# A change to a kernel

A Trainium2 kernel in raw Bass. Each change is traced through the code before it is run; then its result is given, and at the end why.

## The inputs

From the reference program:

~~~python
kernel_name = 'mk_dlrm_tower_d1_rec_r8_f29b60'
~~~

The reference program's inputs, by name, type and shape:

~~~text
r_dense_features: float32 [2048, 128]
ids: int32 [2048, 26]
tbl_0: float32 [1000, 128]
tbl_1: float32 [125000, 128]
tbl_2: float32 [12500, 128]
tbl_3: float32 [1250, 128]
tbl_4: float32 [12500, 128]
tbl_5: float32 [1000, 128]
tbl_6: float32 [1250, 128]
tbl_7: float32 [1000, 128]
tbl_8: float32 [1000, 128]
tbl_9: float32 [1000, 128]
tbl_10: float32 [12500, 128]
tbl_11: float32 [1000, 128]
tbl_12: float32 [1250, 128]
tbl_13: float32 [1250, 128]
tbl_14: float32 [1250, 128]
tbl_15: float32 [1000, 128]
tbl_16: float32 [1000, 128]
tbl_17: float32 [12500, 128]
tbl_18: float32 [1250, 128]
tbl_19: float32 [1250, 128]
tbl_20: float32 [1000, 128]
tbl_21: float32 [1000, 128]
tbl_22: float32 [1250, 128]
tbl_23: float32 [1000, 128]
tbl_24: float32 [1250, 128]
tbl_25: float32 [12500, 128]
W_top1: float32 [607, 512]
b_top1: float32 [512]
W_top2: float32 [512, 256]
b_top2: float32 [256]
W_top3: float32 [256, 1]
~~~

## The kernel

This version passes the check below.

~~~python
from contextlib import ExitStack
import numpy as np
import concourse.bass as bass
from concourse import mybir
F32 = mybir.dt.float32
F32R = mybir.dt.float32r
F16 = mybir.dt.float16
I32 = mybir.dt.int32
ALU = mybir.AluOpType
ACT = mybir.ActivationFunctionType
P = 128
TABLES = 26
N = TABLES + 1
B = 2048
HOT_ROWS = 1000
HOT = 9
ROWS = [1000, 125000, 12500, 1250, 12500, 1000, 1250, 1000, 1000, 1000, 12500, 1000, 1250, 1250, 1250, 1000, 1000,
        12500, 1250, 1250, 1000, 1000, 1250, 1000, 1250, 12500]
HOT_TABLES = [f for f in range(TABLES) if ROWS[f] == HOT_ROWS][:HOT]
GATHERED_TABLES = [f for f in range(TABLES) if f not in HOT_TABLES]
GATHERED = len(GATHERED_TABLES)
FEATURES = [0] + [1 + f for f in GATHERED_TABLES + HOT_TABLES]
HOT_FEATURE = 1 + GATHERED
HOT_P = 125
HOT_STEPS = HOT_ROWS // HOT_P
HOT_CUT = 112
TILE_COUNT = B // P
GROUP = 256
GROUPS = B // GROUP
TILES = GROUP // P
EMBED_SLOTS = 2 * TILES
SLOT_PLACES = N // HOT_STEPS
RAW_PLACES = TILES * SLOT_PLACES + 1
RING = 2
PAIR = 2
PAIR_ROWS = HOT * GROUPS // PAIR
HALF = N // 2
UNITS = HALF + 1
CHUNKS = 3
UNIT_P = UNITS * N // CHUNKS
H1, H2 = 512, 256
H1_CHUNKS, H2_CHUNKS = H1 // P, H2 // P
BLOCK = 4
TILE_BLOCKS = P // BLOCK
GROUP_BLOCKS = GROUP // BLOCK
ROUND_BLOCKS = 16
TILE_ROUNDS = TILE_BLOCKS // ROUND_BLOCKS
ROUNDS = TILES * TILE_ROUNDS
PER_BANK = 4
TILE_BANKS = -(-GATHERED // PER_BANK)
TRANSPOSE_USES = TILES * TILE_BANKS
EVEN_BANKS, ODD_BANKS = -(-TILE_BANKS // 2), TILE_BANKS // 2
SCRATCH = 4096
FIRST_IDS = 2 * TILES
MLP_USES = H1_CHUNKS + H2_CHUNKS + 1
STEPS = [
    "G0 Q0 H0 Q1 S0 M0 H1 G1 H2 W0 M1 Q2 W1 M2 H3 W2 Q3 Q4 W3 M3 D0".split(),
    "G0 Q0 H4 W4 M4 E0 Q1 H5 W5 G1 H6 Q2 M5 Q3 Q4 H7 H8 M6".split(),
]
LAST_STEPS = [
    "G0 Q0 S0 M0 Q1 G1 M1 M2 Q2 M3 D0 M4 Q3 M5 M6 Q4".split(),
    "G0 G1".split(),
]
FIRST_STEPS = "H0 Q0 H1 Q1 H2 H3 Q2 H4 H5 Q3 H6 H7 Q4 E0 H8".split()
def dlrm_tower(nc, dense_t, ids, hot_ids, row_numbers, tables, w1_dense, w1_again, w1_units, b1, w2, b2, w3, identity, late_rows, bounce, y):
    ctx = ExitStack()
    with ctx:
        def sb(name, shape, dtype):
            return ctx.enter_context(nc.sbuf_tensor(name, shape, dtype))
        def ps(name, shape):
            return ctx.enter_context(nc.psum_tensor(name, shape, F32))
        def sem(name):
            return ctx.enter_context(nc.semaphore(name))
        identity_sb = sb("identity_sb", [P, P], F32)
        late_sb = sb("late_sb", [P, HALF], I32)
        w1d_hi = sb("w1d_hi", [P, H1], F32R)
        w1d_lo = sb("w1d_lo", [P, H1], F32R)
        w1u_hi = sb("w1u_hi", [UNIT_P, CHUNKS, H1], F32R)
        w1u_lo = sb("w1u_lo", [UNIT_P, CHUNKS, H1], F32R)
        w2_hi = sb("w2_hi", [P, H1_CHUNKS, H2], F32R)
        w2_lo = sb("w2_lo", [P, H1_CHUNKS, H2], F32R)
        w3_sb = sb("w3_sb", [P, H2_CHUNKS], F32)
        b1_sb = sb("b1_sb", [P, H1_CHUNKS], F32)
        b2_sb = sb("b2_sb", [P, H2_CHUNKS], F32)
        ids_sb = sb("ids_sb", [P, TILE_COUNT, TABLES], I32)
        rows = sb("rows", [P, TILES, GATHERED, P], F32)
        dense_sb = sb("dense_sb", [P, 2, GROUP], F32)
        hot_ids_sb = sb("hot_ids_sb", [PAIR_ROWS, PAIR * GROUP], F16)
        selector = sb("selector", [PAIR_ROWS, PAIR_ROWS], F16)
        row_numbers_sb = sb("row_numbers_sb", [HOT_P, HOT_STEPS], F32)
        table_hi = sb("table_hi", [HOT_P, HOT, HOT_STEPS, P], F32R)
        table_lo = sb("table_lo", [HOT_P, HOT, HOT_STEPS, P], F32R)
        one_hot = sb("one_hot", [HOT_P, RING, HOT_STEPS, GROUP], F32R)
        embed_t = sb("embed_t", [P, EMBED_SLOTS, P, N], F32)
        units = sb("units", [P, 2, UNITS, GROUP_BLOCKS], F32)
        packed_hi = sb("packed_hi", [UNIT_P, BLOCK, CHUNKS, GROUP_BLOCKS], F32R)
        packed_lo = sb("packed_lo", [UNIT_P, BLOCK, CHUNKS, GROUP_BLOCKS], F32R)
        dense_hi = sb("dense_hi", [P, BLOCK, GROUP_BLOCKS], F32R)
        dense_lo = sb("dense_lo", [P, BLOCK, GROUP_BLOCKS], F32R)
        hidden1_hi = sb("hidden1_hi", [P, H1_CHUNKS, GROUP], F32R)
        hidden1_lo = sb("hidden1_lo", [P, H1_CHUNKS, GROUP], F32R)
        scratch = sb("scratch", [P, 4, GROUP], F32)
        hidden2_first = sb("hidden2_first", [P, GROUP], F32)
        y_sb = sb("y_sb", [P, TILE_COUNT], F32)
        def by_chunk(at):
            return at.rearrange("p (s c q) -> p s c q", s=BLOCK, c=CHUNKS)
        packed_raw = by_chunk(scratch[0:UNIT_P, 0:CHUNKS, :].rearrange("p c b -> p (c b)"))
        hidden1_raw = scratch[:, 0:2, :]
        last_packed_raw = by_chunk(rows[0:UNIT_P, 0, 0:2 * CHUNKS, :].rearrange("p c d -> p (c d)"))
        y_rows = scratch[0:TILE_COUNT, 0, 0:P]
        hidden2 = [hidden2_first[:, :], scratch[:, CHUNKS, :]]
        spare = [embed_t[0:HOT_P, slot].rearrange("p b f -> p (b f)") for slot in range(TILES, EMBED_SLOTS)]
        places = [x[:, at * HOT_STEPS * P:(at + 1) * HOT_STEPS * P] for x in spare for at in range(SLOT_PLACES)]
        places.append(scratch[0:HOT_P, :, :].rearrange("p c b -> p (c b)"))
        raw_tables = [places[k % RAW_PLACES].rearrange("p (j d) -> p j d", d=P) for k in range(HOT)]
        landing = [scratch[:, 0:2, :].rearrange("p c b -> p (c b)"), scratch[:, 2:4, :].rearrange("p c b -> p (c b)"),
                   units[:, 1].rearrange("p k q -> p (k q)")[:, 0:H1]]
        w1d_sb, w1a_sb = landing[0], landing[1]
        transpose_ps = ps("transpose_ps", [P, 2, PER_BANK, P])
        gram_ps = ps("gram_ps", [P, 2, 512])
        hot_ids_ps = ps("hot_ids_ps", [P, 512])
        hot_ps = ps("hot_ps", [P, 512])
        mlp_ps = ps("mlp_ps", [P, 2, 512])
        weights_loaded = sem("weights_loaded")
        pieces_loaded = sem("pieces_loaded")
        const_loaded = sem("const_loaded")
        late_loaded = sem("late_loaded")
        ids_loaded = [sem("first_ids_loaded"), sem("other_ids_loaded")]
        gathered = [[sem(f"gathered{i}_{u}") for u in range(TILE_BANKS)] for i in range(TILES)]
        dense_loaded = sem("dense_loaded")
        dense_placed = sem("dense_placed")
        raw_loaded = [sem(f"raw_loaded{k}") for k in range(HOT)]
        hi_split = sem("hi_split")
        lo_split = sem("lo_split")
        hot_ids_loaded = sem("hot_ids_loaded")
        selector_ready = sem("selector_ready")
        hot_ids_ready = sem("hot_ids_ready")
        one_hot_ready = sem("one_hot_ready")
        hot_ready = sem("hot_ready")
        hot_copied = sem("hot_copied")
        banks_zeroed = sem("banks_zeroed")
        weights_hi = sem("weights_hi")
        weights_lo = sem("weights_lo")
        w1_summed = sem("w1_summed")
        transposed = sem("transposed")
        even_copied = sem("even_copied")
        odd_copied = sem("odd_copied")
        gram_ready = sem("gram_ready")
        late_copied = sem("late_copied")
        early_copied = sem("early_copied")
        units_stored = sem("units_stored")
        units_packed = sem("units_packed")
        dense_split_hi = sem("dense_split_hi")
        dense_split_lo = sem("dense_split_lo")
        units_hi = sem("units_hi")
        units_lo = sem("units_lo")
        hidden1_split = sem("hidden1_split")
        mlp_ready = sem("mlp_ready")
        mlp_copied = sem("mlp_copied")
        y_stored = sem("y_stored")
        pieces = [(landing[c][0:UNIT_P], w1u_hi[:, c, :], w1u_lo[:, c, :]) for c in range(CHUNKS)]
        pieces.append((scratch[:, :, :], w2_hi[:, :, :], w2_lo[:, :, :]))
        pieces.append((w1d_sb, w1d_hi[:, :], w1d_lo[:, :]))
        def features(u):
            return range(1 + u * GATHERED // TILE_BANKS, 1 + (u + 1) * GATHERED // TILE_BANKS)
        def embed_slot(g, t2):
            return (TILES * g + t2) % EMBED_SLOTS
        def over_group(g, f):
            first = embed_slot(g, 0)
            return embed_t[:, first:first + TILES, :, f]
        def dense_group(g):
            return dense_sb[:, g % 2, :]
        def dense_columns(g):
            return dense_group(g).rearrange("p (q s) -> p s q", s=BLOCK)
        def gram_slot(i, first, last):
            return gram_ps[:, i % 2, 0:ROUND_BLOCKS * N].rearrange("p (q m) -> p q m", m=N)[:, :, first:last]
        def hot_bank(n):
            return hot_ps[:, 0:GROUP] if n % 2 == 0 else mlp_ps[:, 1, 0:GROUP]
        def bank_copies(tile, u):
            return tile * (EVEN_BANKS if u % 2 == 0 else ODD_BANKS) + u // 2 + 1
        def embed_source(t2, u):
            return transpose_ps[:, (t2 * TILE_BANKS + u) % 2, 0:len(features(u)), :]
        def embed_target(g, t2, u):
            f = features(u)
            return embed_t[:, embed_slot(g, t2), :, f[0]:f[-1] + 1].rearrange("p b n -> p n b")
        def unit_slot(buf, r, first, last):
            return units[:, buf, first:last, r * ROUND_BLOCKS:(r + 1) * ROUND_BLOCKS].rearrange("p k q -> p q k")
        block = ctx.enter_context(nc.Block())
        @block.sync
        def _(sp):
            def load_ids(part, tiles):
                sp.dma_start(ids_sb[:, tiles, :], ids[:, tiles, :]).then_inc(ids_loaded[part], 16)
            def load_dense(g):
                if g >= 2:
                    sp.wait_ge(dense_placed, g - 1)
                    sp.wait_ge(dense_split_lo, g - 1)
                sp.dma_start(dense_group(g), dense_t[:, g * GROUP:(g + 1) * GROUP]).then_inc(dense_loaded, 16)
            def load_hot_table(k):
                if k >= RAW_PLACES:
                    sp.wait_ge(lo_split, k - RAW_PLACES + 1)
                for p in (slice(0, HOT_CUT), slice(HOT_CUT, HOT_P)):
                    sp.dma_start(raw_tables[k][p],
                                 tables[HOT_TABLES[k]].rearrange("(p j) d -> p j d", p=HOT_P)[p]).then_inc(raw_loaded[k], 16)
            def pack(g, buf, landing):
                sp.wait_ge(early_copied, ROUNDS * (g + 1))
                sp.dma_start(bounce, units[:, buf].rearrange("p k q -> p (k q)")).then_inc(units_stored, 16)
                sp.wait_ge(units_stored, 16 * (g + 1))
                by_row = bounce.rearrange("(s n) x -> s (n x)", s=BLOCK)[:, 0:N * UNITS * GROUP_BLOCKS]
                sp.dma_start(landing.rearrange("p s c q -> p s (c q)"),
                             by_row.rearrange("s (p x) -> p s x", p=UNIT_P)).then_inc(units_packed, 16)
            load_ids(0, slice(0, FIRST_IDS))
            sp.dma_start(identity_sb[:, :], identity).then_inc(const_loaded, 16)
            sp.dma_start(row_numbers_sb[:, :], row_numbers).then_inc(const_loaded, 16)
            load_hot_table(0)
            load_hot_table(1)
            load_ids(1, slice(FIRST_IDS, TILE_COUNT))
            load_dense(0)
            sp.dma_start(late_sb[:, :], late_rows).then_inc(late_loaded, 16)
            for k in range(2, min(HOT, RAW_PLACES)):
                load_hot_table(k)
            sp.dma_start(b1_sb[:, :], b1).then_inc(weights_loaded, 16)
            sp.dma_start(b2_sb[:, :], b2).then_inc(weights_loaded, 16)
            sp.dma_start(w3_sb[:, :], w3).then_inc(weights_loaded, 16)
            for k in range(RAW_PLACES, HOT):
                load_hot_table(k)
            load_dense(1)
            sp.wait_ge(lo_split, HOT)
            for c in range(CHUNKS):
                sp.dma_start(pieces[c][0], w1_units.rearrange("(p c) h -> c p h", c=CHUNKS)[c]).then_inc(pieces_loaded, 16)
            sp.wait_ge(weights_lo, CHUNKS)
            sp.dma_start(scratch[:, :, :], w2.rearrange("(c p) h -> p c h", p=P)).then_inc(weights_loaded, 16)
            sp.wait_ge(weights_lo, CHUNKS + 1)
            sp.dma_start(w1d_sb, w1_dense).then_inc(weights_loaded, 16)
            sp.dma_start(w1a_sb, w1_again).then_inc(weights_loaded, 16)
            sp.wait_ge(weights_lo, len(pieces))
            for g in range(GROUPS - 1):
                if g + 2 < GROUPS:
                    load_dense(g + 2)
                pack(g, g % 2, packed_raw)
            sp.wait_ge(units_packed, 16 * (GROUPS - 1))
            pack(GROUPS - 1, 1, last_packed_raw)
            sp.wait_ge(mlp_copied, MLP_USES * GROUPS + 2)
            sp.dma_start(y.rearrange("(t p) c -> t (p c)", p=P), y_rows).then_inc(y_stored, 16)
            sp.wait_ge(y_stored, 16)
        @block.gpsimd
        def _(pool):
            def gather(tile):
                t2 = tile % TILES
                if tile == 0:
                    pool.wait_ge(ids_loaded[0], 16)
                elif tile == FIRST_IDS:
                    pool.wait_ge(ids_loaded[1], 16)
                for u in range(TILE_BANKS):
                    if tile >= TILES:
                        pool.wait_ge(transposed, TILE_BANKS * (tile - TILES) + u + 1)
                    for f in features(u):
                        table = GATHERED_TABLES[f - 1]
                        nc.gpsimd.indirect_dma_start(
                            rows[:, t2, f - 1, :], None, tables[table],
                            bass.IndirectOffsetOnAxis(ids_sb[:, tile, table:table + 1], 0)).then_inc(gathered[t2][u], 16)
            nc.gpsimd.dma_start(hot_ids_sb[:, :], hot_ids).then_inc(hot_ids_loaded, 16)
            for tile in range(TILE_COUNT):
                gather(tile)
        def next_tile(g, buf, t2):
            return (g, buf, 1) if t2 == 0 else (g + 1, 1 - buf, 0)
        @block.scalar
        def _(act):
            def embed_copy(g, buf, t2, u):
                act.wait_ge(transposed, TRANSPOSE_USES * g + t2 * TILE_BANKS + u + 1)
                nc.scalar.copy(embed_target(g, t2, u), embed_source(t2, u)).then_inc(even_copied, 1)
            def mlp_copy(g, buf, m):
                act.wait_ge(mlp_ready, MLP_USES * g + m + 1)
                src = mlp_ps[:, m % 2, 0:GROUP]
                if m < H1_CHUNKS:
                    if m >= 2:
                        act.wait_ge(hidden1_split, H1_CHUNKS * g + m - 1)
                    nc.scalar.activation(hidden1_raw[:, m % 2, :], src, ACT.Relu, bias=b1_sb[:, m:m + 1])
                    nc.scalar.activation(hidden1_hi[:, m, :], src, ACT.Relu, bias=b1_sb[:, m:m + 1]).then_inc(mlp_copied, 1)
                elif m < H1_CHUNKS + H2_CHUNKS:
                    c = m - H1_CHUNKS
                    nc.scalar.activation(hidden2[c].rearrange("p (q s) -> p s q", s=BLOCK),
                                         src.rearrange("p (s q) -> p s q", s=BLOCK),
                                         ACT.Relu, bias=b2_sb[:, c:c + 1]).then_inc(mlp_copied, 1)
                else:
                    nc.scalar.copy(y_sb[:, bass.ds(g * TILES, TILES)], src[:, 0:TILES]).then_inc(mlp_copied, 1)
            def dense_place(g):
                act.wait_ge(dense_loaded, 16 * (g + 1))
                if g >= 2:
                    act.wait_ge(gram_ready, ROUNDS * (g - 1))
                nc.scalar.copy(over_group(g, 0), dense_group(g).rearrange("p (t b) -> p t b", t=TILES)).then_inc(dense_placed, 1)
            def dense_upper(g):
                if g >= 1:
                    act.wait_ge(mlp_ready, MLP_USES * (g - 1) + H1_CHUNKS)
                nc.scalar.copy(dense_hi[:, :, :], dense_columns(g)).then_inc(dense_split_hi, 1)
            def units_upper(g, landing=packed_raw):
                act.wait_ge(units_packed, 16 * (g + 1))
                nc.scalar.copy(packed_hi[:, :, :, :], landing).then_inc(units_hi, 1)
            def late_columns(g, buf, r):
                act.wait_ge(gram_ready, ROUNDS * g + r + 1)
                nc.scalar.copy(unit_slot(buf, r, 0, UNITS), gram_slot(r, HALF, N)).then_inc(late_copied, 1)
            def hot_copy(g, k, buf):
                act.wait_ge(hot_ready, HOT * g + k + 1)
                out = over_group(g, HOT_FEATURE + k)
                nc.scalar.copy(out, hot_bank(k).rearrange("p (t b) -> p t b", t=TILES)).then_inc(hot_copied, 1)
            def group(g, buf, steps, mlp_before=True):
                for t2 in range(TILES):
                    for step, n in [(x[0], int(x[1:])) for x in steps[t2]]:
                        if step == "G":
                            late_columns(g, buf, t2 * TILE_ROUNDS + n)
                        elif step == "Q" and n % 2 == 0:
                            embed_copy(*next_tile(g, buf, t2), n)
                        elif step == "H":
                            hot_copy(g + 1, n, 1 - buf)
                        elif step == "E":
                            dense_place(g + 1)
                        elif step == "D":
                            dense_upper(g)
                        elif step == "S" and mlp_before:
                            units_upper(g - 1)
                        elif step == "M" and mlp_before:
                            mlp_copy(g - 1, 1 - buf, n)
                        elif step == "W" and not mlp_before and n < len(pieces):
                            weights_upper(n)
            act.sem_inc(mlp_copied, 1)
            def split_hi(k):
                act.wait_ge(raw_loaded[k], 16 * 2)
                nc.scalar.copy(table_hi[:, k], raw_tables[k]).then_inc(hi_split, 1)
            def weights_upper(n):
                if n < CHUNKS:
                    act.wait_ge(pieces_loaded, 16 * CHUNKS)
                elif n == CHUNKS:
                    act.wait_ge(weights_loaded, 16 * 4)
                else:
                    act.wait_ge(w1_summed, 1)
                loaded, hi, _ = pieces[n]
                nc.scalar.copy(hi, loaded).then_inc(weights_hi, 1)
            split_hi(0)
            for step, n in [(x[0], int(x[1:])) for x in FIRST_STEPS]:
                if step == "H":
                    if n + 1 < HOT:
                        split_hi(n + 1)
                    hot_copy(0, n, 0)
                elif step == "E":
                    dense_place(0)
                elif n % 2 == 0:
                    embed_copy(0, 0, 0, n)
            group(0, 0, STEPS, False)
            for i in range(GROUPS // 2 - 1):
                group(2 * i + 1, 1, STEPS)
                group(2 * i + 2, 0, STEPS)
            group(GROUPS - 1, 1, LAST_STEPS)
            units_upper(GROUPS - 1, last_packed_raw)
            for m in range(MLP_USES):
                mlp_copy(GROUPS - 1, 1, m)
            act.wait_ge(mlp_ready, MLP_USES * GROUPS + 1)
            nc.scalar.copy(y_rows, mlp_ps[0:TILE_COUNT, 1, 0:P]).then_inc(mlp_copied, 1)
        @block.vector
        def _(dve):
            def early_columns(g, buf, r):
                dve.wait_ge(late_copied, ROUNDS * g + r + 1)
                rows_taken = late_sb[:, None, :].to_broadcast([P, ROUND_BLOCKS, HALF])
                nc.vector.copy_predicated(unit_slot(buf, r, 1, UNITS), rows_taken, gram_slot(r, 0, HALF)).then_inc(
                    early_copied, 1)
            def make_one_hot(k):
                if k >= RING:
                    dve.wait_ge(hot_ready, k - RING + 1)
                if k % PAIR == 0:
                    dve.wait_ge(hot_ids_ready, k // PAIR + 1)
                ids = hot_ids_ps[0:HOT_P, None, k % PAIR * GROUP:(k % PAIR + 1) * GROUP]
                nc.vector.tensor_tensor(one_hot[:, k % RING], ids.to_broadcast([HOT_P, HOT_STEPS, GROUP]),
                                        row_numbers_sb[:, :, None].to_broadcast([HOT_P, HOT_STEPS, GROUP]),
                                        ALU.is_equal).then_inc(one_hot_ready, 1)
            def embed_copy(g, buf, t2, u):
                dve.wait_ge(transposed, TRANSPOSE_USES * g + t2 * TILE_BANKS + u + 1)
                nc.vector.tensor_copy(embed_target(g, t2, u), embed_source(t2, u)).then_inc(odd_copied, 1)
            def lower(whole, hi, lo):
                return nc.vector.tensor_tensor(lo, whole, hi.bitcast(F32), ALU.subtract)
            def split_lo(k):
                dve.wait_ge(hi_split, k + 1)
                lower(raw_tables[k], table_hi[:, k], table_lo[:, k]).then_inc(lo_split, 1)
            def dense_lower(g):
                dve.wait_ge(dense_split_hi, g + 1)
                lower(dense_columns(g), dense_hi[:, :, :], dense_lo[:, :, :]).then_inc(dense_split_lo, 1)
            def units_lower(g, landing=packed_raw):
                dve.wait_ge(units_hi, g + 1)
                lower(landing, packed_hi[:, :, :, :], packed_lo[:, :, :, :]).then_inc(units_lo, 1)
            def hidden1_lower(g, m):
                dve.wait_ge(mlp_copied, MLP_USES * g + m + 2)
                lower(hidden1_raw[:, m % 2, :], hidden1_hi[:, m, :], hidden1_lo[:, m, :]).then_inc(hidden1_split, 1)
            def group(g, buf, steps, mlp_before=True):
                for t2 in range(TILES):
                    for step, n in [(x[0], int(x[1:])) for x in steps[t2]]:
                        if step == "G":
                            early_columns(g, buf, t2 * TILE_ROUNDS + n)
                        elif step == "Q" and n % 2 == 1:
                            embed_copy(*next_tile(g, buf, t2), n)
                        elif step == "H" and HOT * (g + 1) + n + RING < GROUPS * HOT:
                            make_one_hot(HOT * (g + 1) + n + RING)
                        elif step == "D":
                            dense_lower(g)
                        elif step == "S" and mlp_before:
                            units_lower(g - 1)
                        elif step == "M" and mlp_before and n < H1_CHUNKS:
                            hidden1_lower(g - 1, n)
                        elif step == "W" and not mlp_before and n <= CHUNKS:
                            dve.wait_ge(weights_hi, n + 1)
                            lower(*pieces[n]).then_inc(weights_lo, 1)
                        elif step == "W" and not mlp_before and n == len(pieces):
                            dve.wait_ge(weights_hi, n)
                            lower(*pieces[n - 1]).then_inc(weights_lo, 1)
                        elif step == "W" and not mlp_before:
                            dve.wait_ge(weights_loaded, 16 * 6)
                            nc.vector.tensor_tensor(w1d_sb, w1d_sb, w1a_sb, ALU.add).then_inc(w1_summed, 1)
            nc.vector.memset(gram_ps[:, :, :], 0.0).then_inc(banks_zeroed, 1)
            dve.wait_ge(const_loaded, 16 * 2)
            nc.vector.tensor_copy(selector[:, :], identity_sb[0:PAIR_ROWS, 0:PAIR_ROWS]).then_inc(selector_ready, 1)
            make_one_hot(0)
            split_lo(0)
            make_one_hot(1)
            for step, n in [(x[0], int(x[1:])) for x in FIRST_STEPS]:
                if step == "H":
                    if n + 1 < HOT:
                        split_lo(n + 1)
                    make_one_hot(n + RING)
                elif step == "Q" and n % 2 == 1:
                    embed_copy(0, 0, 0, n)
            dve.wait_ge(late_loaded, 16)
            group(0, 0, STEPS, False)
            for i in range(GROUPS // 2 - 1):
                group(2 * i + 1, 1, STEPS)
                group(2 * i + 2, 0, STEPS)
            group(GROUPS - 1, 1, LAST_STEPS)
            units_lower(GROUPS - 1, last_packed_raw)
            for m in range(H1_CHUNKS):
                hidden1_lower(GROUPS - 1, m)
        @block.tensor
        def _(pe):
            odd_bank = {"tables": 0, "stages": 0}
            ids_bank = {"next": None}
            def transposes(g, buf, t2, u):
                tile = TILES * g + t2
                pe.wait_ge(gathered[t2][u], 16 * len(features(u)) * (g + 1))
                if u >= 2:
                    pe.wait_ge(even_copied if u % 2 == 0 else odd_copied, bank_copies(tile, u - 2))
                elif tile >= 1:
                    last = u + TILE_BANKS - 2
                    pe.wait_ge(even_copied if last % 2 == 0 else odd_copied, bank_copies(tile - 1, last))
                for i, f in enumerate(features(u)):
                    last = nc.tensor.transpose(transpose_ps[:, (t2 * TILE_BANKS + u) % 2, i, :], rows[:, t2, f - 1, :], identity_sb[:, :])
                last.then_inc(transposed, 1)
            def broadcast_ids(pair):
                if pair >= 1:
                    pe.wait_ge(one_hot_ready, PAIR * pair)
                ids_bank["next"] = None
                nc.tensor.matmul(hot_ids_ps[0:HOT_P, :],
                                 selector[:, pair:pair + 1].to_broadcast([PAIR_ROWS, HOT_P]), hot_ids_sb[:, :],
                                 start=True, stop=True).then_inc(hot_ids_ready, 1)
            def look_up(g, n):
                k = g * HOT + n
                spread_next_ids()
                pe.wait_ge(one_hot_ready, k + 1)
                if g == 0:
                    pe.wait_ge(lo_split, n + 1)
                if n == 0 and k >= 1:
                    pe.wait_ge(hot_copied, k)
                elif k >= 2:
                    pe.wait_ge(hot_copied, k - 1)
                if n % 2 == 1 and odd_bank["stages"]:
                    pe.wait_ge(mlp_copied, odd_bank["stages"])
                for step in range(HOT_STEPS):
                    for table in (table_hi, table_lo):
                        last = nc.tensor.matmul(hot_bank(n), table[:, n, step, :], one_hot[:, k % RING, step, :],
                                                start=(step == 0 and table is table_hi),
                                                stop=(step == HOT_STEPS - 1 and table is table_lo))
                last.then_inc(hot_ready, 1)
                if n % 2 == 1:
                    odd_bank["tables"] = k + 1
                if k % PAIR == 0 and k + PAIR < GROUPS * HOT:
                    ids_bank["next"] = k // PAIR + 1
            def spread_next_ids():
                if ids_bank["next"] is not None:
                    broadcast_ids(ids_bank["next"])
            def gram(g, buf, t2, n, first):
                r = t2 * TILE_ROUNDS + n
                if n == 0:
                    pe.wait_ge(even_copied, bank_copies(TILES * g + t2, TILE_BANKS - 1))
                    pe.wait_ge(odd_copied, bank_copies(TILES * g + t2, TILE_BANKS - 2))
                    pe.wait_ge(hot_copied, HOT * (g + 1))
                    pe.wait_ge(dense_placed, g + 1)
                if not (first and r < 2):
                    pe.wait_ge(early_copied, ROUNDS * g + r - 1)
                slot = embed_slot(g, t2)
                for q in range(ROUND_BLOCKS):
                    for s in range(BLOCK):
                        b = (n * ROUND_BLOCKS + q) * BLOCK + s
                        last = nc.tensor.matmul(gram_ps[32 * s:32 * s + N, r % 2, q * N:(q + 1) * N],
                                                embed_t[:, slot, b, :], embed_t[:, slot, b, :], start=True, stop=True)
                last.then_inc(gram_ready, 1)
            def three_products(out, w, x, start, stop):
                nc.tensor.matmul(out, w[0], x[0], start=start, stop=False)
                nc.tensor.matmul(out, w[0], x[1], start=False, stop=False)
                return nc.tensor.matmul(out, w[1], x[0], start=False, stop=stop)
            def mlp(g, buf, m):
                out = mlp_ps[:, m % 2, 0:GROUP]
                need = H1_CHUNKS + H2_CHUNKS if m == H1_CHUNKS + H2_CHUNKS else max(m - 1, 0)
                pe.wait_ge(mlp_copied, MLP_USES * g + need + 1)
                if m % 2 == 1:
                    pe.wait_ge(hot_copied, odd_bank["tables"])
                    odd_bank["stages"] = MLP_USES * g + m + 2
                if m < H1_CHUNKS:
                    h = slice(m * P, (m + 1) * P)
                    if m == 0:
                        pe.wait_ge(dense_split_lo, g + 1)
                    three_products(out, (w1d_hi[:, h], w1d_lo[:, h]), (dense_hi[:, :, :], dense_lo[:, :, :]), True, False)
                    if m == 0:
                        pe.wait_ge(units_lo, g + 1)
                    for c in range(CHUNKS):
                        last = three_products(out, (w1u_hi[:, c, h], w1u_lo[:, c, h]),
                                              (packed_hi[:, :, c, :], packed_lo[:, :, c, :]), False, c == CHUNKS - 1)
                elif m < H1_CHUNKS + H2_CHUNKS:
                    h = slice((m - H1_CHUNKS) * P, (m - H1_CHUNKS + 1) * P)
                    for c in range(H1_CHUNKS):
                        if m == H1_CHUNKS:
                            pe.wait_ge(hidden1_split, H1_CHUNKS * g + c + 1)
                        last = three_products(out, (w2_hi[:, c, h], w2_lo[:, c, h]),
                                              (hidden1_hi[:, c, :], hidden1_lo[:, c, :]), c == 0, c == H1_CHUNKS - 1)
                else:
                    for t in range(TILES):
                        for c in range(H2_CHUNKS):
                            last = nc.tensor.matmul(out[:, t:t + 1], hidden2[c][:, t * P:(t + 1) * P], w3_sb[:, c:c + 1],
                                                    start=(c == 0), stop=(c == H2_CHUNKS - 1))
                last.then_inc(mlp_ready, 1)
            def group(g, buf, steps, first=False):
                for t2 in range(TILES):
                    for step, n in [(x[0], int(x[1:])) for x in steps[t2]]:
                        if step == "G":
                            gram(g, buf, t2, n, first)
                        elif step == "Q":
                            transposes(*next_tile(g, buf, t2), n)
                        elif step == "H":
                            look_up(g + 1, n)
                        elif step == "M" and not first:
                            mlp(g - 1, 1 - buf, n)
                        if step in "GQM":
                            spread_next_ids()
            pe.wait_ge(const_loaded, 16 * 2)
            pe.wait_ge(selector_ready, 1)
            pe.wait_ge(hot_ids_loaded, 16)
            broadcast_ids(0)
            for step, n in [(x[0], int(x[1:])) for x in FIRST_STEPS]:
                if step == "H":
                    look_up(0, n)
                elif step == "Q":
                    transposes(0, 0, 0, n)
                    spread_next_ids()
            pe.wait_ge(banks_zeroed, 1)
            group(0, 0, STEPS, first=True)
            pe.wait_ge(weights_loaded, 16 * 6)
            pe.wait_ge(weights_lo, len(pieces))
            for i in range(GROUPS // 2 - 1):
                group(2 * i + 1, 1, STEPS)
                group(2 * i + 2, 0, STEPS)
            group(GROUPS - 1, 1, LAST_STEPS)
            for m in range(MLP_USES):
                mlp(GROUPS - 1, 1, m)
            pe.wait_ge(mlp_copied, MLP_USES * GROUPS + 1)
            nc.tensor.transpose(mlp_ps[0:TILE_COUNT, 1, 0:P], y_sb[:, :], identity_sb[:, :]).then_inc(mlp_ready, 1)
def unit_rows():
    def pair(i, j):
        i, j = min(i, j), max(i, j)
        return P + i * N - i * (i + 1) // 2 + (j - i - 1)
    seen, rows = set(), -np.ones((N, UNITS), int)
    for k in range(UNITS):
        for n in range(N):
            m = k - 1 if k and k <= n < k + HALF else HALF + k
            row = pair(FEATURES[n], FEATURES[m]) if n != m else -1
            if row not in seen | {-1}:
                seen.add(row)
                rows[n, k] = row
    assert len(seen) == N * (N - 1) // 2
    return rows.reshape(-1)
def by_partition(x):
    return np.ascontiguousarray(x.reshape(-1, P).T)
def kernel(**inputs):
    import concourse.bacc as bacc
    from concourse.bass_utils import run_bass_kernel_spmd
    a = {name: np.asarray(x) for name, x in inputs.items()}
    pairs = P + N * (N - 1) // 2
    w1 = a["W_top1"]
    where = unit_rows()
    w1_units = np.zeros((UNITS * N, H1), w1.dtype)
    w1_units[where >= 0] = w1[where[where >= 0]]
    late = np.zeros((BLOCK, 32, HALF), np.int32)
    for k in range(1, UNITS):
        late[:, k:k + HALF, k - 1] = 1
    given = {
        "dense_t": np.ascontiguousarray(a["r_dense_features"].T),
        "ids": np.ascontiguousarray(a["ids"].reshape(TILE_COUNT, P, TABLES).transpose(1, 0, 2)), "hot_ids": np.ascontiguousarray(a["ids"].T[HOT_TABLES].reshape(HOT, GROUPS, GROUP).transpose(1, 0, 2)).reshape(
            PAIR_ROWS, PAIR * GROUP),
        "row_numbers": np.arange(HOT_ROWS, dtype=np.float32).reshape(HOT_P, HOT_STEPS),
        **{f"table{f}": a[f"tbl_{f}"] for f in range(TABLES)},
        "w1_dense": np.ascontiguousarray(w1[0:P]), "w1_again": np.ascontiguousarray(w1[pairs:]), "w1_units": w1_units,
        "b1": by_partition(a["b_top1"]), "w2": a["W_top2"], "b2": by_partition(a["b_top2"]), "w3": by_partition(a["W_top3"]),
        "identity": np.eye(P, dtype=np.float32), "late_rows": late.reshape(P, HALF),
    }
    nc = bacc.Bacc("TRN2", target_bir_lowering=False, num_devices=1, dynamic_dma_scratch_size=SCRATCH)
    aps = {n: nc.dram_tensor(n, x.shape, mybir.dt.from_np(x.dtype), kind="ExternalInput").ap() for n, x in given.items()}
    y = nc.dram_tensor("y", (B, 1), F32, kind="ExternalOutput").ap()
    bounce = nc.dram_tensor("bounce", (P, UNITS * GROUP_BLOCKS), F32, kind="Internal").ap()
    tables = [aps.pop(f"table{f}") for f in range(TABLES)]
    dlrm_tower(nc, tables=tables, bounce=bounce, y=y, **aps)
    result = run_bass_kernel_spmd(nc, [given], core_ids=[0])
    return result.results[0]["y"]
~~~

## The check

Each version is built for the chip and then run in the instruction-level simulator with its race detector on. The run must end, and the outputs must be finite and agree with the reference within bounds. A version can fail by a data race, a semaphore race, a deadlock, NaN or inf, wrong values, a read of memory that it has not written, or a refusal by the build. The simulator fills memory that was never written with NaN and refuses most reads of bytes that still belong to an earlier tile.

## Change 1, to the kernel above

~~~diff
--- before.py
+++ after.py
@@ -101,13 +101,12 @@
         hidden1_lo = sb("hidden1_lo", [P, H1_CHUNKS, GROUP], F32R)
         scratch = sb("scratch", [P, 4, GROUP], F32)
         hidden2_first = sb("hidden2_first", [P, GROUP], F32)
-        y_sb = sb("y_sb", [P, TILE_COUNT], F32)
+        y_sb = sb("y_sb", [1, 2, GROUP], F32)
         def by_chunk(at):
             return at.rearrange("p (s c q) -> p s c q", s=BLOCK, c=CHUNKS)
         packed_raw = by_chunk(scratch[0:UNIT_P, 0:CHUNKS, :].rearrange("p c b -> p (c b)"))
         hidden1_raw = scratch[:, 0:2, :]
         last_packed_raw = by_chunk(rows[0:UNIT_P, 0, 0:2 * CHUNKS, :].rearrange("p c d -> p (c d)"))
-        y_rows = scratch[0:TILE_COUNT, 0, 0:P]
         hidden2 = [hidden2_first[:, :], scratch[:, CHUNKS, :]]
         spare = [embed_t[0:HOT_P, slot].rearrange("p b f -> p (b f)") for slot in range(TILES, EMBED_SLOTS)]
         places = [x[:, at * HOT_STEPS * P:(at + 1) * HOT_STEPS * P] for x in spare for at in range(SLOT_PLACES)]
@@ -152,6 +151,8 @@
         units_packed = sem("units_packed")
         dense_split_hi = sem("dense_split_hi")
         dense_split_lo = sem("dense_split_lo")
+        last_units_hi = sem("last_units_hi")
+        last_units_lo = sem("last_units_lo")
         units_hi = sem("units_hi")
         units_lo = sem("units_lo")
         hidden1_split = sem("hidden1_split")
@@ -176,6 +177,10 @@
             return gram_ps[:, i % 2, 0:ROUND_BLOCKS * N].rearrange("p (q m) -> p q m", m=N)[:, :, first:last]
         def hot_bank(n):
             return hot_ps[:, 0:GROUP] if n % 2 == 0 else mlp_ps[:, 1, 0:GROUP]
+        def mlp_bank(g, m):
+            if g == GROUPS - 1 and 2 <= m < H1_CHUNKS:
+                return gram_ps[:, m % 2, 0:GROUP]
+            return mlp_ps[:, m % 2, 0:GROUP]
         def bank_copies(tile, u):
             return tile * (EVEN_BANKS if u % 2 == 0 else ODD_BANKS) + u // 2 + 1
         def embed_source(t2, u):
@@ -208,6 +213,9 @@
                 by_row = bounce.rearrange("(s n) x -> s (n x)", s=BLOCK)[:, 0:N * UNITS * GROUP_BLOCKS]
                 sp.dma_start(landing.rearrange("p s c q -> p s (c q)"),
                              by_row.rearrange("s (p x) -> p s x", p=UNIT_P)).then_inc(units_packed, 16)
+            def store_y(g):
+                sp.wait_ge(mlp_copied, MLP_USES * (g + 1) + 1)
+                sp.dma_start(y[g * GROUP:(g + 1) * GROUP, :].rearrange("b c -> c b"), y_sb[:, g % 2, :]).then_inc(y_stored, 16)
             load_ids(0, slice(0, FIRST_IDS))
             sp.dma_start(identity_sb[:, :], identity).then_inc(const_loaded, 16)
             sp.dma_start(row_numbers_sb[:, :], row_numbers).then_inc(const_loaded, 16)
@@ -237,11 +245,13 @@
                 if g + 2 < GROUPS:
                     load_dense(g + 2)
                 pack(g, g % 2, packed_raw)
+                if g >= 1:
+                    store_y(g - 1)
+            store_y(GROUPS - 2)
             sp.wait_ge(units_packed, 16 * (GROUPS - 1))
             pack(GROUPS - 1, 1, last_packed_raw)
-            sp.wait_ge(mlp_copied, MLP_USES * GROUPS + 2)
-            sp.dma_start(y.rearrange("(t p) c -> t (p c)", p=P), y_rows).then_inc(y_stored, 16)
-            sp.wait_ge(y_stored, 16)
+            store_y(GROUPS - 1)
+            sp.wait_ge(y_stored, 16 * GROUPS)
         @block.gpsimd
         def _(pool):
             def gather(tile):
@@ -270,7 +280,7 @@
                 nc.scalar.copy(embed_target(g, t2, u), embed_source(t2, u)).then_inc(even_copied, 1)
             def mlp_copy(g, buf, m):
                 act.wait_ge(mlp_ready, MLP_USES * g + m + 1)
-                src = mlp_ps[:, m % 2, 0:GROUP]
+                src = mlp_bank(g, m)
                 if m < H1_CHUNKS:
                     if m >= 2:
                         act.wait_ge(hidden1_split, H1_CHUNKS * g + m - 1)
@@ -282,7 +292,9 @@
                                          src.rearrange("p (s q) -> p s q", s=BLOCK),
                                          ACT.Relu, bias=b2_sb[:, c:c + 1]).then_inc(mlp_copied, 1)
                 else:
-                    nc.scalar.copy(y_sb[:, bass.ds(g * TILES, TILES)], src[:, 0:TILES]).then_inc(mlp_copied, 1)
+                    if g >= 2:
+                        act.wait_ge(y_stored, 16 * (g - 1))
+                    nc.scalar.copy(y_sb[:, g % 2, :], src[0:1, :]).then_inc(mlp_copied, 1)
             def dense_place(g):
                 act.wait_ge(dense_loaded, 16 * (g + 1))
                 if g >= 2:
@@ -349,11 +361,11 @@
                 group(2 * i + 1, 1, STEPS)
                 group(2 * i + 2, 0, STEPS)
             group(GROUPS - 1, 1, LAST_STEPS)
-            units_upper(GROUPS - 1, last_packed_raw)
+            act.wait_ge(units_packed, 16 * GROUPS)
+            for c in range(CHUNKS):
+                nc.scalar.copy(packed_hi[:, :, c, :], last_packed_raw[:, :, c, :]).then_inc(last_units_hi, 1)
             for m in range(MLP_USES):
                 mlp_copy(GROUPS - 1, 1, m)
-            act.wait_ge(mlp_ready, MLP_USES * GROUPS + 1)
-            nc.scalar.copy(y_rows, mlp_ps[0:TILE_COUNT, 1, 0:P]).then_inc(mlp_copied, 1)
         @block.vector
         def _(dve):
             def early_columns(g, buf, r):
@@ -430,7 +442,9 @@
                 group(2 * i + 1, 1, STEPS)
                 group(2 * i + 2, 0, STEPS)
             group(GROUPS - 1, 1, LAST_STEPS)
-            units_lower(GROUPS - 1, last_packed_raw)
+            for c in range(CHUNKS):
+                dve.wait_ge(last_units_hi, c + 1)
+                lower(last_packed_raw[:, :, c, :], packed_hi[:, :, c, :], packed_lo[:, :, c, :]).then_inc(last_units_lo, 1)
             for m in range(H1_CHUNKS):
                 hidden1_lower(GROUPS - 1, m)
         @block.tensor
@@ -501,7 +515,7 @@
                 nc.tensor.matmul(out, w[0], x[1], start=False, stop=False)
                 return nc.tensor.matmul(out, w[1], x[0], start=False, stop=stop)
             def mlp(g, buf, m):
-                out = mlp_ps[:, m % 2, 0:GROUP]
+                out = mlp_bank(g, m)
                 need = H1_CHUNKS + H2_CHUNKS if m == H1_CHUNKS + H2_CHUNKS else max(m - 1, 0)
                 pe.wait_ge(mlp_copied, MLP_USES * g + need + 1)
                 if m % 2 == 1:
@@ -525,11 +539,40 @@
                         last = three_products(out, (w2_hi[:, c, h], w2_lo[:, c, h]),
                                               (hidden1_hi[:, c, :], hidden1_lo[:, c, :]), c == 0, c == H1_CHUNKS - 1)
                 else:
-                    for t in range(TILES):
-                        for c in range(H2_CHUNKS):
-                            last = nc.tensor.matmul(out[:, t:t + 1], hidden2[c][:, t * P:(t + 1) * P], w3_sb[:, c:c + 1],
-                                                    start=(c == 0), stop=(c == H2_CHUNKS - 1))
+                    for c in range(H2_CHUNKS):
+                        last = nc.tensor.matmul(out[0:1, :], w3_sb[:, c:c + 1], hidden2[c],
+                                                start=(c == 0), stop=(c == H2_CHUNKS - 1))
                 last.then_inc(mlp_ready, 1)
+            def last_mlp():
+                g = GROUPS - 1
+                pe.wait_ge(dense_split_lo, g + 1)
+                pe.wait_ge(mlp_copied, MLP_USES * g + 1)
+                for m in range(H1_CHUNKS):
+                    if m == 2:
+                        pe.wait_ge(early_copied, ROUNDS * GROUPS)
+                    h = slice(m * P, (m + 1) * P)
+                    three_products(mlp_bank(g, m), (w1d_hi[:, h], w1d_lo[:, h]), (dense_hi[:, :, :], dense_lo[:, :, :]), True, False)
+                for m in range(H1_CHUNKS):
+                    h = slice(m * P, (m + 1) * P)
+                    for c in range(CHUNKS):
+                        if m == 0:
+                            pe.wait_ge(last_units_lo, c + 1)
+                        last = three_products(mlp_bank(g, m), (w1u_hi[:, c, h], w1u_lo[:, c, h]),
+                                              (packed_hi[:, :, c, :], packed_lo[:, :, c, :]), False, c == CHUNKS - 1)
+                    last.then_inc(mlp_ready, 1)
+                for part in (range(H1_CHUNKS - 1), range(H1_CHUNKS - 1, H1_CHUNKS)):
+                    for m in range(H1_CHUNKS, H1_CHUNKS + H2_CHUNKS):
+                        if part[0] == 0:
+                            pe.wait_ge(mlp_copied, MLP_USES * g + m - H1_CHUNKS + 2)
+                        h = slice((m - H1_CHUNKS) * P, (m - H1_CHUNKS + 1) * P)
+                        for c in part:
+                            if m == H1_CHUNKS:
+                                pe.wait_ge(hidden1_split, H1_CHUNKS * g + c + 1)
+                            last = three_products(mlp_bank(g, m), (w2_hi[:, c, h], w2_lo[:, c, h]),
+                                                  (hidden1_hi[:, c, :], hidden1_lo[:, c, :]), c == 0, c == H1_CHUNKS - 1)
+                        if part[-1] == H1_CHUNKS - 1:
+                            last.then_inc(mlp_ready, 1)
+                mlp(g, 1, MLP_USES - 1)
             def group(g, buf, steps, first=False):
                 for t2 in range(TILES):
                     for step, n in [(x[0], int(x[1:])) for x in steps[t2]]:
@@ -561,10 +604,7 @@
                 group(2 * i + 1, 1, STEPS)
                 group(2 * i + 2, 0, STEPS)
             group(GROUPS - 1, 1, LAST_STEPS)
-            for m in range(MLP_USES):
-                mlp(GROUPS - 1, 1, m)
-            pe.wait_ge(mlp_copied, MLP_USES * GROUPS + 1)
-            nc.tensor.transpose(mlp_ps[0:TILE_COUNT, 1, 0:P], y_sb[:, :], identity_sb[:, :]).then_inc(mlp_ready, 1)
+            last_mlp()
 def unit_rows():
     def pair(i, j):
         i, j = min(i, j), max(i, j)
~~~

### Trace

1. The diff, hunk by hunk.
- `y_sb` becomes `[1, 2, GROUP]`; `y_rows` goes.
- New semaphores `last_units_hi`, `last_units_lo`.
- `mlp_bank(g, m)`: for g = 7 and m = 2, 3 it gives `gram_ps` banks 0, 1; otherwise `mlp_ps[m % 2]`.
- SP: `store_y(g)` per group, placed after `pack`; the final wait is `y_stored` ≥ 128.
- ACT `mlp_copy`: source `mlp_bank`; stage 6 writes `y_sb[:, g % 2, :]` after a `y_stored` wait.
- ACT tail: `packed_hi` copied per chunk; the `y_rows` copy goes.
- DVE tail: `packed_lo` per chunk.
- PE: stage 6 swaps operands, output `out[0:1, :]`; `last_mlp()` replaces the tail loop and the transpose.

2. Constants. `GROUPS` = 8, `TILES` = 2, `ROUNDS` = 4, `MLP_USES` = 7, `H1_CHUNKS` = 4. `mlp_copied` starts at 1 through `act.sem_inc`, so after the copy of stage (g, m) it stands at 7g + m + 2.

3. Where stage 6 falls. In `STEPS`, `M6` for group g−1 is the last step of tile 1 of group g. In `LAST_STEPS` all of M0..M6 for group 6 sit in tile 0 of group 7.

4. SP order:
- trip 0: `load_dense(2)`, `pack(0)`.
- trip 1: `load_dense(3)`, `pack(1)`, `store_y(0)` at `mlp_copied` ≥ 8.
- trip 3: `load_dense(5)`, `pack(3)`, `store_y(2)` at ≥ 22.
- trip 6: `pack(6)`, `store_y(5)` at ≥ 43; then `store_y(6)` at ≥ 50, `pack(7)`, `store_y(7)` at ≥ 57.
The value 7(g+1)+1 equals 7g + 6 + 2, the count right after the y copy of group g, so each store reads a finished half.

5. Can SP deadlock? `pack(1)` needs `early_copied` ≥ 8, the last G of group 1, which precedes `M6`. `store_y(0)` needs the M6 copy of group 0 at the end of group 1, and that needs `load_dense(2)` and `pack(0)`, both in trip 0. `load_dense(4)` comes after it and is first needed by `E0` in group 3. `store_y(6)` needs S0 and M0..M6 in tile 0 of group 7, hence `pack(6)`, already issued; its y copy needs `y_stored` ≥ 80, store 4, issued in trip 5. `pack(7)` follows. No cycle forms.

6. `y_stored`, the waits. ACT: `if g >= 2: act.wait_ge(y_stored, 16 * (g - 1))`. For g = 2 the value is 16, meant as store 0 having read half 0. For g = 3 it is 32, for g = 7 it is 96. All eight stores increment this one semaphore by 16.

7. Question: can store g−1 supply increments meant to come from store g−2? The Trainium skill, "DMA: Bandwidth & Descriptors", states that HWDGE completion is not FIFO per issuing engine, that the sequencer posts 16 − k of the increment at issue, and that two DMAs in flight on one semaphore can fill each other's count. So the wait for 16 is sound only if store 1 is issued after store 0 has completed, or after the wait.
- Store 1 is issued at `mlp_copied` ≥ 15, the end of group 2, once `pack(2)` has been issued in trip 2.
- ACT's wait for 16 is in `mlp_copy(2, ·, 6)`, at the end of group 3. Store 1 is therefore not behind that wait.
- Between `store_y(0)` and `store_y(1)` SP executes waits on `dense_placed`, `dense_split_lo`, `early_copied`, `units_stored` ≥ 48 and `mlp_copied` ≥ 15. None names `y_stored`. `units_stored` belongs to the `bounce` DMA.
- Does `mlp_copied` ≥ 15 imply store 0 landed? The y copy of group 1 has no `y_stored` wait, since `g >= 2` is false. No engine has observed `y_stored` at that point.
So stores 0 and 1 are both unordered incrementers when ACT waits for 16, and either can meet it.

8. Another shared DMA semaphore, `dense_loaded`, looks serialized, which would show the difference. For `dense_loaded`, `load_dense(g)` waits `dense_placed` ≥ g−1, the placing of group g−2 only; but `dense_split_lo` ≥ g−1 comes from `D0` of group g−2, while `E0` for g−1 follows in tile 1 of that group. From trip 1 on, `pack(g−3)` also precedes; `load_dense(3)` follows `pack(0)`, which needs the last G of group 0, after `E0` placed group 1 only. The lines are unchanged, yet the order holds through `dense_split_lo`: `load_dense(3)` needs `D0` of group 1, after `E0` of group 0 and before `E0` of group 1, so ACT's wait for 48 is not ahead of it either.

9. Correction to step 8: serialization is not shown for `dense_loaded`. Load 2 (trip 0) and load 3 (trip 1) are both issued before ACT waits for 48 at `E0` in group 1, with only `pack(0)` between, whose `units_stored` wait concerns another DMA. The passing kernel thus carries this shape: a later DMA on SP, separated from the earlier one by a waited DMA on the same queue. The DMA page's strongly ordered semaphore write lands after earlier writes of that engine; the 128-partition `bounce` store uses all 16 engines, so `units_stored` ≥ 16(g+1) covers every earlier SP DMA's writes. Applied to step 7: `sp.wait_ge(units_stored, 48)` in `pack(2)` lies between stores 0 and 1, and likewise `pack(g+1)` between stores g−1 and g up to store 5. That closes those pairs.

10. The tail. `store_y(5)` ends trip 6 and `store_y(GROUPS - 2)` follows directly, with no `pack` between. Store 6 waits `mlp_copied` ≥ 50, whose copy waited `y_stored` ≥ 80, covering stores 0–4 only. Store 5 may still be in flight. ACT's wait for 96 at g = 7 protects half 1 against store 5's read, and store 6 can meet it: five stores plus store 6 give 96. `pack(7)` waits on `units_stored` ≥ 128 afterwards, and ACT's tail waits `units_packed` ≥ 128, so by hardware ordering both stores are complete and 96 is passed at 112. The value 96 itself can be reached by two different increments, though the wait comes after both.

11. PSUM in `last_mlp`. Four groups open in four distinct banks, each with `start=True`. `mlp_ps` banks are free at `mlp_copied` ≥ 50; `gram_ps` at `early_copied` ≥ 32, which follows the late copies. Stage 4 waits ≥ 51 (bank 0 read), stage 5 waits ≥ 52 (bank 1 read); stage 6 waits 49 + 6 + 1 = 56, after stages 4 and 5. `mlp_ready` increments arrive in order 50..56.

12. `packed_hi` chunks: PE's stage-3 reads of group 6 precede ACT's wait on `mlp_ready`; DVE saw `mlp_copied` in `hidden1_lower`. `last_units_lo` ≥ c+1 orders each chunk. Stage 6 gives `[1, 256]` fp32 in batch order, from `hidden2` already un-permuted.

13. Weighing. Values, PSUM banks and liveness close. What is left is `y_stored`: stores 5 and 6 lack a direct order and the wait for 96 is an intermediate value between them, closed only indirectly through `units_stored` and `units_packed`. A semaphore race there is the most probable first report; a pass is the close second.

Verdict before the run: it fails with a semaphore race (chance of passing: 45 in 100).

### Result

The version failed with a semaphore race.

~~~text
SemaphoreRace: Activation (I-1344) waits for semaphore $156 y_stored >= 16, which can be met by SP (I-107) (incremented it to 16) and also by SP (I-116) (incremented it to 32): on hardware the wait may pass after either.
~~~

## Trying a fix

Step 7 found this fault, which step 9 wrongly dismissed: Activation's I-1344 waits for `y_stored` >= 16, and SP's I-107 or I-116, the first two stores, can meet it. A repair must order each store after its predecessor's completion; `store_y` covers every pair, including step 10's.

~~~diff
--- before.py
+++ after.py
@@ -215,4 +215,6 @@
                              by_row.rearrange("s (p x) -> p s x", p=UNIT_P)).then_inc(units_packed, 16)
             def store_y(g):
+                if g >= 1:
+                    sp.wait_ge(y_stored, 16 * g)
                 sp.wait_ge(mlp_copied, MLP_USES * (g + 1) + 1)
                 sp.dma_start(y[g * GROUP:(g + 1) * GROUP, :].rearrange("b c -> c b"), y_sb[:, g % 2, :]).then_inc(y_stored, 16)
~~~

Store g is issued only after `y_stored` reaches 16g, so its increments follow those that every earlier wait of ACT counts, and 16 through 96 each have one origin. The new wait names only stores already issued, so no cycle forms. The counts still end at 128. What remains is a fault hidden behind the first report, in the chunked tail or the four PSUM groups of `last_mlp`; recounting their waits shows none, so a pass is likely. Chance of passing: 88 in 100.

The patched version passed the check.

The run confirms that the new wait in `store_y` removes the report, and the check reports no second fault; on a chip it was not run. It cures the fault: each store's increments now follow those of the store before. The overlap of neighbouring stores, which read different halves of `y_sb`, is given up. One semaphore per half, counted in `store_y`, in ACT's wait and at SP's end, would be another place to mend. So the sentence above that a repair "must order each store after its predecessor's completion" is too strict: with a semaphore per half, a store need only follow the earlier store from its own half, and ACT's wait before the y copy already gives that order.

## Why change 1 failed

Where every DMA adds the same 16, as here, and the waiting engine has not already observed the count, an increment that a wait does not count is safe only if it is ordered after the wait or after the increments that the wait counted; otherwise either can meet the wait. The Trainium skill, "DMA: Bandwidth & Descriptors", asks for one semaphore per in-flight slot. Before the change, one store at the end incremented `y_stored`, and `y_sb` had separate columns for each group, so no half was reused.

Chip harm is unclear. That page says a semaphore write lands after the same DMA engine's earlier writes, so `units_stored` ≥ 48 in `pack(2)` may already cover store 0, which the check does not credit as an order between the two stores' increments of `y_stored` (not run on a chip).

The trace in hindsight. The verdict was right, but by the wrong pair: step 13 blamed the wait for 96; the message names the wait for 16. Step 7 had the real cause; step 9 dropped it with "That closes those pairs", though the check does not accept `units_stored` as that order.

Steps 8 and 9 misread `dense_loaded`: step 8's "the order holds through `dense_split_lo`" is false, as step 9 saw, and step 9's claim that loads 2 and 3 "are both issued before ACT waits for 48" is not shown. `load_dense(3)` waits `dense_placed` ≥ 2 and `dense_split_lo` ≥ 2; the latter comes from `D0` of group 1, yet `E0` with its wait for 48 follows in tile 1, so neither line puts load 3 before or after that wait. The passing runs show no report there.

The stores 5/6 doubt was not reported; in the patched version store 6 waits for `y_stored` ≥ 96 first.

To carry over. When a change double-buffers a DMA source and waits on the store's semaphore before reusing a half, check whether the other half's store increments the same semaphore and is ordered neither after that wait nor after the completion of the stores that the wait counts. The same question applies to any wait that counts only some of a semaphore's increments. A wait on a different DMA's semaphore between the two stores did not satisfy the check here.
